# A change to a kernel

A Trainium2 kernel in raw Bass. Each change is traced through the code before it is run; then its result is given, and at the end why.

## The inputs

From the reference program:

~~~python
kernel_name = 'mk_conv_preact_d1_conv_nchw2048_r4_e35d4c'
_drawn_inputs = setup_inputs
def setup_inputs(seed: int=0):
    np.random.seed(seed)
    _w = jnp.asarray
    def _rec_inputs():
        import jax
        import jax.numpy as jnp
        _gk = jax.random.key(seed)
        x = -0.0004039 + 1 * jax.random.normal(jax.random.fold_in(_gk, 1), (4, 512, 32, 48), jnp.float32)
        return x
    x = _rec_inputs()
    def _L0_conv_setup():
        import jax, jax.numpy as jnp
        import numpy as np
        key = jax.random.key(seed)
        k1, k2, k3 = jax.random.split(key, 3)
        N, C, H, W = (4, 512, 32, 48)
        feature = jax.random.normal(k1, (N, C, H, W), dtype=jnp.float32)
        conv_w = jax.random.normal(k2, (C, C, 1, 9), dtype=jnp.float32) * 0.01
        conv_b = jax.random.normal(k3, (C,), dtype=jnp.float32) * 0.01
        prelu_a = jnp.asarray(0.25, dtype=jnp.float32)
        return {'feature': feature, 'conv_w': conv_w, 'conv_b': conv_b, 'prelu_a': prelu_a}
    _L0_conv_all = _L0_conv_setup()
    _L0_conv_in = {k: v for k, v in _L0_conv_all.items() if k in ('conv_w', 'conv_b', 'prelu_a')}
    del _L0_conv_all
    return {'x': x, 'L0_conv_conv_w': _L0_conv_in['conv_w'], 'L0_conv_conv_b': _L0_conv_in['conv_b'], 'L0_conv_prelu_a': _L0_conv_in['prelu_a']}
def setup_inputs(seed=0):
    import zlib
    import numpy as np
    out = dict(_drawn_inputs(seed))
    spreads = {}
    factors = {'L0_conv_conv_b': 8.0}
    for name, (base, spread) in spreads.items():
        noise = np.random.default_rng([zlib.crc32(name.encode()), seed]).standard_normal(out[name].shape)
        drawn = base * np.exp(spread * noise) if base else spread * noise
        out[name] = jnp.asarray(drawn.astype(out[name].dtype))
    for name, factor in factors.items():
        out[name] = (out[name] * factor).astype(out[name].dtype)
    return out
~~~

## The kernel

This version passes the check below.

~~~python
from contextlib import ExitStack
import concourse.bass as bass
from concourse import mybir
ALU = mybir.AluOpType
ACT = mybir.ActivationFunctionType
F32 = mybir.dt.float32
P = 128
GROUP = 16
EPS = 1e-5
UNITS = [(0, 0), (0, 1), (0, 2), (0, 3), (1, 0), (1, 1), (1, 2), (2, 0), (3, 0),
         (2, 1), (3, 1), (2, 2), (3, 2), (1, 3), (2, 3), (3, 3)]
FIRST = [[(0, 0), (0, 1)],
         [(1, 0), (2, 0), (0, 2), (0, 3), (1, 1), (1, 2)],
         [(3, 0), (2, 1), (3, 1), (2, 2), (3, 2), (1, 3), (2, 3), (3, 3)]]
ORDER = [("part", 0), ("whole", 0), ("part", 1), ("part", 2), ("whole", 1), ("whole", 2), ("part", 3), ("whole", 3)]
PIECES = {13: [16, 32], 14: [16, 32], 15: [16, 16, 8, 4, 4]}
BY_ACT = {**{b: 2 for b in (0, 1, 2, 4, 5, 6, 8, 9, 10, 12)}, 13: 0, 15: 0}
BATCHES = [(0, 0, 4), (1, 0, 4), (2, 0, 4), (3, 0, 3), (3, 3, 4)]
KEEP_UP = {(10, 0): 4, (12, 0): 3, (13, 1): 2, (14, 0): 2, (14, 1): 3, (15, 1): 2}
EARLY = 8
CHUNK = 4
LATER = 10
PER_STEP = 2
def scan_program(nc, x, w, par, out):
    KT, N, _, W, H = x.shape
    COLS = N * H
    FEAT = KT * COLS
    C = KT * P
    FWD = W - 1
    STEPS = 2 * FWD
    NBLK = KT * N
    BLK = W * H
    UNIT = 16
    FULL = UNIT * H
    assert KT == 4 and N == 4 and W == 48 and FEAT == FULL
    with ExitStack() as ctx:
        def sb(name, shape):
            return ctx.enter_context(nc.sbuf_tensor(name, shape, F32))
        def sem(name):
            return ctx.enter_context(nc.semaphore(name))
        xin = sb("xin", [P, KT, N, W, H])
        state = sb("state", [P, W, KT, COLS])
        w_t = sb("w_t", [P, KT, C])
        above = sb("above", [P, 2, KT, COLS])
        below = sb("below", [P, 2, KT, COLS])
        same_group = sb("same_group", [P, P])
        params = sb("params", [P, KT + 1])
        centre = sb("centre", [P, P])
        negative = sb("negative", [P, KT + 1])
        minus_half = sb("minus_half", [P, N])
        bstat = sb("bstat", [P, NBLK, 10, 3])
        chan = sb("chan", [P, KT, N, 2])
        dev = sb("dev", [P, KT, N])
        dev2 = sb("dev2", [P, KT, N])
        var_eps = sb("var_eps", [P, KT, N])
        mean = sb("mean", [P, KT, N])
        rstd = sb("rstd", [P, KT, N])
        psum = ctx.enter_context(nc.psum_tensor("psum", [P, 8, FULL], F32))
        gdev = psum[:, 5, P:P + 1]
        gmean = psum[:, 4, NBLK:2 * NBLK].rearrange("p (k n) -> p k n", k=KT)
        idle = psum[:, 5, 0:P]
        def gvar(t):
            k, n0, n1 = BATCHES[t]
            bank = 7 if t == len(BATCHES) - 1 else 6
            return psum[:, bank, k * N + n0:k * N + n1]
        def pieces(b):
            return PIECES.get(b, [W])
        x_loaded = [[sem(f"x_loaded{b}_{i}") for i in range(len(pieces(b)))] for b in range(NBLK)]
        w_loaded = [sem(f"w_loaded{k}") for k in range(KT)]
        params_loaded = sem("params_loaded")
        negated = sem("negated")
        counts_set = sem("counts_set")
        group_step = sem("group_step")
        group_made = sem("group_made")
        act_step = sem("act_step")
        act_stats = sem("act_stats")
        stats_done = sem("stats_done")
        chan_done = sem("chan_done")
        gmean_done = sem("gmean_done")
        dev_done = sem("dev_done")
        subtracted = sem("subtracted")
        centre_step = sem("centre_step")
        centre_made = sem("centre_made")
        dev2_done = sem("dev2_done")
        gvar_done = sem("gvar_done")
        var_done = sem("var_done")
        mean_kept = sem("mean_kept")
        rstd_done = sem("rstd_done")
        centred = sem("centred")
        early_done = sem("early_done")
        first_done = sem("first_done")
        norm_done = sem("norm_done")
        tile_done = sem("tile_done")
        above_done = sem("above_done")
        below_done = sem("below_done")
        part_done = sem("part_done")
        state_ready = sem("state_ready")
        out_ready = sem("out_ready")
        input_added = sem("input_added")
        early_stored = sem("early_stored")
        spare_ready = sem("spare_ready")
        stored = sem("stored")
        SROW, XROW = W * FEAT, NBLK * BLK
        def reg(eng, value, low, high):
            return value if isinstance(value, int) else eng.snap(value, min_val=low, max_val=high)
        def ready(eng, ap):
            eng.lower_ap(ap)
            return ap
        def state_tile(eng, step, o):
            return bass.AP(state, reg(eng, step * FEAT + o * COLS, 0, SROW - COLS), [[SROW, P], [1, COLS]])
        def state_step(eng, step):
            return bass.AP(state, reg(eng, step * FEAT, 0, SROW - FEAT), [[SROW, P], [H, NBLK], [1, H]])
        def xin_step(eng, step):
            return bass.AP(xin, reg(eng, step * H, 0, BLK - H), [[XROW, P], [BLK, NBLK], [1, H]])
        def source(j, forward):
            return j if forward else j * -1 + STEPS
        def target(j, forward):
            return j + 1 if forward else j * -1 + (STEPS - 1)
        def loop(eng, first, last, body):
            n = (last - first) // 2
            if n > 1:
                with eng.Fori(0, n) as turn:
                    for u in range(2):
                        body(turn * 2 + (first + u), (first + u) % 2)
                first += 2 * n
            for j in range(first, last):
                body(j, j % 2)
        def units(b):
            found = []
            begin = 0
            for i, size in enumerate(pieces(b)):
                for w0 in range(begin, begin + size, UNIT):
                    found.append((w0, min(w0 + UNIT, begin + size), i))
                begin += size
            return [(w0, w1, i, BY_ACT.get(b) == nth) for nth, (w0, w1, i) in enumerate(found)]
        def record(b, i):
            return sum(1 if by_act else 2 for _, _, _, by_act in units(b)[:i])
        def x_part(b, w0, w1):
            return xin[:, b // N, b % N, w0:w1, :].rearrange("p w h -> p (w h)")
        act_blocks = [b for b in range(NBLK) if any(u[3] for u in units(b))]
        spare = state[:, W - 1, :, :]
        block = ctx.enter_context(nc.Block())
        @block.sync
        def _(sp):
            for b in range(NBLK):
                w0 = 0
                for i, size in enumerate(pieces(b)):
                    sp.dma_start(xin[:, b // N, b % N, w0:w0 + size, :],
                                 x[b // N, b % N, :, w0:w0 + size, :]).then_inc(x_loaded[b][i], 16)
                    w0 += size
            for k in range(KT):
                sp.dma_start(w_t[:, k, :], w[k * P:(k + 1) * P, :]).then_inc(w_loaded[k], 16)
            for i in range(FWD - 1):
                step = W - 1 - i
                sp.wait_ge(out_ready, i + 1)
                sp.dma_start(out[step], state[:, step, :, :]).then_inc(early_stored if i == 0 else stored, 16)
            sp.wait_ge(spare_ready, 1)
            sp.dma_start(out[1], spare).then_inc(stored, 16)
            sp.wait_ge(state_ready, 4 * (STEPS - 1) + KT - 1)
            sp.dma_start(out[0, :, 0:KT - 1, :], state[:, 0, 0:KT - 1, :]).then_inc(stored, 16)
            sp.wait_ge(state_ready, 4 * STEPS)
            sp.dma_start(out[0, :, KT - 1, :], state[:, 0, KT - 1, :]).then_inc(stored, 16)
            sp.wait_ge(early_stored, 16)
            sp.wait_ge(stored, 16 * (FWD + 1))
        @block.tensor
        def _(pe):
            def group_means(t):
                k, n0, n1 = BATCHES[t]
                pe.wait_ge(chan_done, t + 1)
                if n1 - n0 == 1:
                    nc.tensor.matmul(gdev, centre[:, :], chan[:, k, n0:n1, 0], start=True, stop=True).then_inc(dev_done, 1)
                nc.tensor.matmul(gmean[:, k, n0:n1], same_group[:, :], chan[:, k, n0:n1, 0],
                                 start=True, stop=True).then_inc(gmean_done, 1)
                nc.tensor.matmul(gvar(t), same_group[:, :], chan[:, k, n0:n1, 1], start=True, stop=False)
            def group_variances(t):
                k, n0, n1 = BATCHES[t]
                pe.wait_ge(dev2_done, t + 1)
                nc.tensor.matmul(gvar(t), same_group[:, :], dev2[:, k, n0:n1],
                                 start=False, stop=True).then_inc(gvar_done, 1)
            def keep_up(b, i):
                pe.wait_ge(x_loaded[b][i], 16)
                with pe.Fori(0, KEEP_UP[b, i]):
                    for _ in range(2):
                        nc.tensor.matmul(idle, same_group[:, :], same_group[:, :], start=True, stop=True)
            def first_units(units):
                for k, o in units:
                    if (k, o) in ((0, 0), (1, 0), (2, 0)):
                        pe.wait_ge(w_loaded[k], 16)
                        pe.wait_ge(early_done, k * (EARLY // CHUNK) + 1)
                    if (k, o) == (KT - 1, 0):
                        pe.wait_ge(w_loaded[k], 16)
                        pe.wait_ge(first_done, 1)
                    mm = nc.tensor.matmul(psum[:, o, 0:COLS], w_t[:, k, o * P:(o + 1) * P], state[:, 0, k, :],
                                          start=k == 0, stop=k == KT - 1)
                    if k == KT - 1:
                        mm.then_inc(tile_done, 1)
            pe.wait_ge(group_made, 1)
            pe.wait_ge(centre_made, 1)
            for t in range(2):
                group_means(t)
                group_variances(t)
            keep_up(10, 0)
            group_means(2)
            group_variances(2)
            keep_up(12, 0)
            keep_up(13, 1)
            keep_up(14, 0)
            keep_up(14, 1)
            keep_up(15, 1)
            group_means(3)
            group_variances(3)
            first_units(FIRST[0])
            group_means(4)
            group_variances(4)
            first_units(FIRST[1])
            first_units(FIRST[2])
            def slot(forward):
                def body(j, par):
                    xs = [ready(pe, state_tile(pe, source(j, forward), k)) for k in range(KT)]
                    before = [reg(pe, j * 4 + (k - 3), 1, 4 * STEPS) for k in range(KT)]
                    seen = set()
                    for k, o in UNITS:
                        if k not in seen:
                            seen.add(k)
                            pe.wait_ge(state_ready, before[k])
                        mm = nc.tensor.matmul(psum[:, 4 * par + o, 0:COLS], w_t[:, k, o * P:(o + 1) * P],
                                              xs[k], start=k == 0, stop=k == 3)
                        if k == 3:
                            mm.then_inc(tile_done, 1)
                return body
            loop(pe, 1, FWD, slot(True))
            loop(pe, FWD, STEPS, slot(False))
        @block.scalar
        def _(act):
            act.dma_start(params[:, :], par[:, :]).then_inc(params_loaded, 16)
            act.wait_ge(counts_set, 1)
            junk = state[:, W - 1, :, :].rearrange("p k c -> p (k c)")
            done = 0
            for b in act_blocks:
                for i, (w0, w1, piece, by_act) in enumerate(units(b)):
                    if not by_act:
                        continue
                    rec = bstat[:, b, record(b, i), :]
                    act.wait_ge(x_loaded[b][piece], 16)
                    nc.scalar.activation(junk, x_part(b, w0, w1), ACT.Identity, scale=1.0 / FULL,
                                         accum_out=rec[:, 1:2]).then_inc(act_step, 1)
                    done += 1
                    act.wait_ge(act_step, done)
                    nc.scalar.activation(junk, x_part(b, w0, w1), ACT.Square, scale=-1.0, bias=rec[:, 1:2],
                                         accum_out=rec[:, 2:3]).then_inc(act_stats, 1)
                    act.wait_ge(act_stats, done)
            act.wait_ge(params_loaded, 16)
            nc.scalar.mul(negative[:, :], params[:, :], -1.0).then_inc(negated, 1)
            act.wait_ge(negated, 1)
            def body(j, par):
                nth = [reg(act, j * 4 + (o + 1), 1, 4 * STEPS) for o in range(KT)]
                for o in range(KT):
                    act.wait_ge(tile_done, nth[o])
                    z = psum[:, 4 * par + o, 0:COLS]
                    nc.scalar.activation(above[:, par, o, :], z, ACT.Relu, bias=params[:, o:o + 1],
                                         scale=1.0).then_inc(above_done, 1)
                    nc.scalar.activation(below[:, par, o, :], z, ACT.Relu, bias=negative[:, o:o + 1],
                                         scale=-1.0).then_inc(below_done, 1)
            loop(act, 0, STEPS, body)
        @block.vector
        def _(dve):
            def unit_stats(b, i):
                w0, w1, piece, _ = units(b)[i]
                dve.wait_ge(x_loaded[b][piece], 16)
                return nc.vector.bn_stats(bstat[:, b, record(b, i):record(b, i) + 2, :].rearrange("p r v -> p (r v)"),
                                          x_part(b, w0, w1))
            def block_stats(b, between=()):
                between = list(between)
                for i, u in enumerate(units(b)):
                    if not u[3]:
                        last = unit_stats(b, i)
                        if between:
                            between.pop(0)()
                last.then_inc(stats_done, 1)
            def channel_stats(b):
                dve.wait_ge(stats_done, b + 1)
                if b in act_blocks:
                    dve.wait_ge(act_stats, act_blocks.index(b) + 1)
                used = record(b, len(units(b)))
                return nc.vector.bn_aggr(chan[:, b // N, b % N, :],
                                         bstat[:, b, 0:used, :].rearrange("p r v -> p (r v)"))
            def deviations(t):
                k, n0, n1 = BATCHES[t]
                if n1 - n0 == 1:
                    dve.wait_ge(dev_done, 1)
                    nc.vector.tensor_scalar(dev2[:, k, n0:n1], gdev, gdev, None, ALU.mult).then_inc(dev2_done, 1)
                    dve.wait_ge(gmean_done, t + 1)
                else:
                    dve.wait_ge(gmean_done, t + 1)
                    nc.vector.tensor_tensor(dev[:, k, n0:n1], chan[:, k, n0:n1, 0], gmean[:, k, n0:n1],
                                            ALU.subtract).then_inc(subtracted, 1)
                    dve.wait_ge(subtracted, t + 1)
                    nc.vector.tensor_tensor(dev2[:, k, n0:n1], dev[:, k, n0:n1], dev[:, k, n0:n1],
                                            ALU.mult).then_inc(dev2_done, 1)
                nc.vector.tensor_copy(mean[:, k, n0:n1], gmean[:, k, n0:n1]).then_inc(mean_kept, 1)
            def variances(t):
                k, n0, n1 = BATCHES[t]
                dve.wait_ge(gvar_done, t + 1)
                nc.vector.tensor_scalar(var_eps[:, k, n0:n1], gvar(t), EPS, None, ALU.add).then_inc(var_done, 1)
            def normalise(n, k, w0, w1):
                return nc.vector.tensor_scalar(
                    state[:, w0:w1, k, n * H:(n + 1) * H], xin[:, k, n, w0:w1, :],
                    mean[:, k, n:n + 1], rstd[:, k, n:n + 1], ALU.subtract, ALU.mult)
            nc.vector.memset(bstat[:, :, :, :], float(FULL)).then_inc(counts_set, 1)
            nc.vector.memset(minus_half[:, :], -0.5).then_inc(counts_set, 1)
            dve.wait_ge(counts_set, 2)
            for b in range(NBLK - 1):
                t = b // N - 1
                block_stats(b, (lambda: deviations(t), lambda: variances(t)) if t >= 0 and b % N == 0 else ())
                if b % N != 0:
                    channel_stats(b - 1)
                if b % N == N - 1:
                    channel_stats(b).then_inc(chan_done, 1)
            b = NBLK - 1
            unit_stats(b, 1)
            channel_stats(b - 1).then_inc(chan_done, 1)
            unit_stats(b, 2)
            deviations(3)
            unit_stats(b, 3)
            variances(3)
            unit_stats(b, 4).then_inc(stats_done, 1)
            channel_stats(b).then_inc(chan_done, 1)
            deviations(4)
            dve.wait_ge(mean_kept, 4)
            dve.wait_ge(rstd_done, 4)
            for n in range(N - 1):
                normalise(n, KT - 1, 0, EARLY)
                if n == 0:
                    variances(4)
            dve.wait_ge(mean_kept, 5)
            dve.wait_ge(rstd_done, 5)
            normalise(3, 3, 0, 2).then_inc(first_done, 1)
            normalise(3, 3, 2, EARLY).then_inc(norm_done, 1)
            def slot(forward):
                def body(j, par):
                    sts = [ready(dve, state_tile(dve, target(j, forward), o)) for o in range(KT)]
                    nth = [reg(dve, j * 4 + (o + 1), 1, 4 * STEPS) for o in range(KT)]
                    def part(o):
                        dve.wait_ge(above_done, nth[o])
                        nc.vector.tensor_tensor(sts[o], above[:, par, o, :], sts[o], ALU.add).then_inc(part_done, 1)
                    def whole(o):
                        dve.wait_ge(part_done, nth[o])
                        dve.wait_ge(below_done, nth[o])
                        nc.vector.scalar_tensor_tensor(sts[o], below[:, par, o, :], negative[:, KT:KT + 1], sts[o],
                                                       ALU.mult, ALU.add).then_inc(state_ready, 1)
                    for what, o in ORDER:
                        (part if what == "part" else whole)(o)
                return body
            later = [(n, k, w0, w0 + LATER) for w0 in range(EARLY, W, LATER) for k in range(KT) for n in range(N)]
            assert (W - EARLY) % LATER == 0
            ahead = PER_STEP
            beside = -(-(len(later) - ahead) // PER_STEP)
            def normalise_more(first, last):
                for q, (n, k, w0, w1) in enumerate(later[first:last]):
                    ins = normalise(n, k, w0, w1)
                    if (first + q + 1) % NBLK == 0:
                        ins.then_inc(norm_done, 1)
            normalise_more(0, ahead)
            dve.wait_ge(norm_done, 1)
            dve.wait_ge(early_done, (KT - 1) * (EARLY // CHUNK))
            dve.wait_ge(negated, 1)
            for j in range(beside):
                if j + 1 >= EARLY and (j + 1 - EARLY) % LATER == 0:
                    chunks = 1 + (j + 1 - EARLY) // LATER
                    assert ahead + j * PER_STEP >= chunks * NBLK, "normalised too late"
                    dve.wait_ge(norm_done, 1 + chunks)
                slot(True)(j, j % 2)
                normalise_more(ahead + j * PER_STEP, ahead + (j + 1) * PER_STEP)
            dve.wait_ge(norm_done, 1 + len(later) // NBLK)
            loop(dve, beside, FWD, slot(True))
            def add_input(step):
                place = ready(dve, state_step(dve, step))
                return nc.vector.tensor_tensor(place, place, ready(dve, xin_step(dve, step)), ALU.add)
            def slot_out(j, par):
                slot(False)(j, par)
                add_input(source(j, False)).then_inc(out_ready, 1)
            add_input(0).then_inc(input_added, 1)
            dve.wait_ge(input_added, 1)
            loop(dve, FWD, STEPS - 1, slot_out)
            slot(False)(STEPS - 1, (STEPS - 1) % 2)
        @block.gpsimd
        def _(pool):
            groups = same_group[:, :].rearrange("p (a b) -> p a b", b=GROUP)
            nc.gpsimd.memset(same_group[:, :], 1.0 / GROUP).then_inc(group_step, 1)
            pool.wait_ge(group_step, 1)
            nc.gpsimd.affine_select(out=groups, in_=groups, compare_op=ALU.is_ge, fill=0.0, base=0,
                                    pattern=[[-GROUP, P // GROUP], [0, GROUP]],
                                    channel_multiplier=1).then_inc(group_step, 1)
            pool.wait_ge(group_step, 2)
            nc.gpsimd.affine_select(out=groups, in_=groups, compare_op=ALU.is_ge, fill=0.0, base=GROUP - 1,
                                    pattern=[[GROUP, P // GROUP], [0, GROUP]],
                                    channel_multiplier=-1).then_inc(group_made, 1)
            pool.wait_ge(group_made, 1)
            nc.gpsimd.tensor_scalar(centre[:, :], same_group[:, :], -1.0, None, ALU.mult).then_inc(centre_step, 1)
            pool.wait_ge(centre_step, 1)
            nc.gpsimd.affine_select(out=centre[:, :], in_=centre[:, :], compare_op=ALU.not_equal,
                                    fill=1.0 - 1.0 / GROUP, base=0, pattern=[[-1, P]],
                                    channel_multiplier=1).then_inc(centre_made, 1)
            pool.wait_ge(counts_set, 2)
            for t, (k, n0, n1) in enumerate(BATCHES):
                pool.wait_ge(var_done, t + 1)
                nc.gpsimd.tensor_tensor(rstd[:, k, n0:n1], var_eps[:, k, n0:n1], minus_half[:, n0:n1],
                                        ALU.pow).then_inc(rstd_done, 1)
                if k == KT - 1:
                    continue
                pool.wait_ge(mean_kept, t + 1)
                pool.wait_ge(rstd_done, t + 1)
                means, rstds = (v[:, k, :].unsqueeze(1).unsqueeze(3).to_broadcast([P, CHUNK, N, H]) for v in (mean, rstd))
                for c in range(EARLY // CHUNK):
                    steps = slice(c * CHUNK, (c + 1) * CHUNK)
                    to = state[:, steps, k, :].rearrange("p w (n h) -> p w n h", n=N)
                    nc.gpsimd.tensor_tensor(to, xin[:, k, :, steps, :].rearrange("p n w h -> p w n h"), means,
                                            ALU.subtract).then_inc(centred, 1)
                    pool.wait_ge(centred, t * (EARLY // CHUNK) + c + 1)
                    nc.gpsimd.tensor_tensor(to, to, rstds, ALU.mult).then_inc(early_done, 1)
            pool.wait_ge(early_stored, 16)
            pool.wait_ge(state_ready, 4 * (STEPS - 1))
            nc.gpsimd.tensor_tensor(spare.rearrange("p k (n h) -> p (k n) h", n=N), state_step(pool, 1),
                                    xin_step(pool, 1), ALU.add).then_inc(spare_ready, 1)
def kernel(**inputs):
    import numpy as np
    import concourse.bacc as bacc
    from concourse.bass_utils import run_bass_kernel_spmd
    x = np.asarray(inputs["x"])
    N, C, H, W = x.shape
    KT = C // P
    taps = np.asarray(inputs["L0_conv_conv_w"])
    bias = np.asarray(inputs["L0_conv_conv_b"]).reshape(KT, P).T
    slope = np.broadcast_to(np.asarray(inputs["L0_conv_prelu_a"]).reshape(1, 1), (P, 1))
    arrays = {
        "in_x": x.reshape(N, KT, P, H, W).transpose(1, 0, 2, 4, 3),
        "in_w": taps[:, :, 0, taps.shape[3] // 2].T,
        "in_par": np.concatenate([bias, slope], axis=1),
    }
    arrays = {name: np.ascontiguousarray(a) for name, a in arrays.items()}
    nc = bacc.Bacc("TRN2", target_bir_lowering=False, num_devices=1, dynamic_dma_scratch_size=1024)
    aps = [nc.dram_tensor(name, a.shape, mybir.dt.from_np(a.dtype), kind="ExternalInput").ap()
           for name, a in arrays.items()]
    out = nc.dram_tensor("out_y", (W, P, KT, N * H), F32, kind="ExternalOutput").ap()
    scan_program(nc, *aps, out)
    r = run_bass_kernel_spmd(nc, [arrays], core_ids=[0])
    y = r.results[0]["out_y"].reshape(W, P, KT, N, H)
    return np.ascontiguousarray(y.transpose(3, 2, 1, 4, 0).reshape(N, C, H, W))
~~~

## The check

Each version is built for the chip and then run in the instruction-level simulator with its race detector on. The run must end, and the outputs must be finite and agree with the reference within bounds. A version can fail by a data race, a semaphore race, a deadlock, NaN or inf, wrong values, a read of memory that it has not written, or a refusal by the build. The simulator fills memory that was never written with NaN and refuses most reads of bytes that still belong to an earlier tile.

## Change 1, to the kernel above

~~~diff
--- before.py
+++ after.py
@@ -9,18 +9,19 @@
 EPS = 1e-5
 UNITS = [(0, 0), (0, 1), (0, 2), (0, 3), (1, 0), (1, 1), (1, 2), (2, 0), (3, 0),
          (2, 1), (3, 1), (2, 2), (3, 2), (1, 3), (2, 3), (3, 3)]
-FIRST = [[(0, 0), (0, 1)],
-         [(1, 0), (2, 0), (0, 2), (0, 3), (1, 1), (1, 2)],
-         [(3, 0), (2, 1), (3, 1), (2, 2), (3, 2), (1, 3), (2, 3), (3, 3)]]
+FIRST = [[(0, 0), (1, 0), (2, 0), (0, 1), (0, 2), (0, 3)],
+         [(3, 0), (1, 1), (2, 1), (3, 1), (1, 2), (2, 2), (3, 2), (1, 3), (2, 3), (3, 3)]]
 ORDER = [("part", 0), ("whole", 0), ("part", 1), ("part", 2), ("whole", 1), ("whole", 2), ("part", 3), ("whole", 3)]
-PIECES = {13: [16, 32], 14: [16, 32], 15: [16, 16, 8, 4, 4]}
-BY_ACT = {**{b: 2 for b in (0, 1, 2, 4, 5, 6, 8, 9, 10, 12)}, 13: 0, 15: 0}
+PIECES = {13: [16, 32], 14: [32, 16], 15: [16, 16, 16]}
+BY_ACT = {**{b: (0, 32) for b in range(0, 12, 2)}, 13: (0, 16), 14: (32, 48)}
 BATCHES = [(0, 0, 4), (1, 0, 4), (2, 0, 4), (3, 0, 3), (3, 3, 4)]
-KEEP_UP = {(10, 0): 4, (12, 0): 3, (13, 1): 2, (14, 0): 2, (14, 1): 3, (15, 1): 2}
+KEEP_UP = {(9, 0): 8, (12, 0): 2, (13, 1): 2, (14, 0): 2, (14, 1): 2, (15, 0): 1}
+SPREAD = [32, 32, 32, 32, 64]
 EARLY = 8
 CHUNK = 4
+OWN = 3
 LATER = 10
-PER_STEP = 2
+PER_STEP = [3, 3, 2, 2, 2, 2]
 def scan_program(nc, x, w, par, out):
     KT, N, _, W, H = x.shape
     COLS = N * H
@@ -32,6 +33,7 @@
     BLK = W * H
     UNIT = 16
     FULL = UNIT * H
+    LAST = len(BATCHES) - 1
     assert KT == 4 and N == 4 and W == 48 and FEAT == FULL
     with ExitStack() as ctx:
         def sb(name, shape):
@@ -48,27 +50,31 @@
         centre = sb("centre", [P, P])
         negative = sb("negative", [P, KT + 1])
         minus_half = sb("minus_half", [P, N])
+        eps = sb("eps", [P, 1])
         bstat = sb("bstat", [P, NBLK, 10, 3])
         chan = sb("chan", [P, KT, N, 2])
-        dev = sb("dev", [P, KT, N])
         dev2 = sb("dev2", [P, KT, N])
         var_eps = sb("var_eps", [P, KT, N])
         mean = sb("mean", [P, KT, N])
         rstd = sb("rstd", [P, KT, N])
         psum = ctx.enter_context(nc.psum_tensor("psum", [P, 8, FULL], F32))
-        gdev = psum[:, 5, P:P + 1]
-        gmean = psum[:, 4, NBLK:2 * NBLK].rearrange("p (k n) -> p k n", k=KT)
         idle = psum[:, 5, 0:P]
+        def spread(t, bank, at):
+            k, n0, n1 = BATCHES[t]
+            return psum[:, bank, at:at + (n1 - n0) * SPREAD[t]].rearrange("p (n r) -> p n r", n=n1 - n0)
+        def gmean(t):
+            return spread(t, 4, 0)
+        def gdev(t):
+            return spread(t, 5 if t == LAST else 4, P)
         def gvar(t):
-            k, n0, n1 = BATCHES[t]
-            bank = 7 if t == len(BATCHES) - 1 else 6
-            return psum[:, bank, k * N + n0:k * N + n1]
+            return spread(t, 7 if t == LAST else 6, 0)
         def pieces(b):
             return PIECES.get(b, [W])
         x_loaded = [[sem(f"x_loaded{b}_{i}") for i in range(len(pieces(b)))] for b in range(NBLK)]
         w_loaded = [sem(f"w_loaded{k}") for k in range(KT)]
         params_loaded = sem("params_loaded")
         negated = sem("negated")
+        counts_step = sem("counts_step")
         counts_set = sem("counts_set")
         group_step = sem("group_step")
         group_made = sem("group_made")
@@ -78,12 +84,12 @@
         chan_done = sem("chan_done")
         gmean_done = sem("gmean_done")
         dev_done = sem("dev_done")
-        subtracted = sem("subtracted")
         centre_step = sem("centre_step")
         centre_made = sem("centre_made")
         dev2_done = sem("dev2_done")
         gvar_done = sem("gvar_done")
         var_done = sem("var_done")
+        last_var_done = sem("last_var_done")
         mean_kept = sem("mean_kept")
         rstd_done = sem("rstd_done")
         centred = sem("centred")
@@ -128,11 +134,17 @@
         def units(b):
             found = []
             begin = 0
+            mine = BY_ACT.get(b, (0, 0))
             for i, size in enumerate(pieces(b)):
-                for w0 in range(begin, begin + size, UNIT):
-                    found.append((w0, min(w0 + UNIT, begin + size), i))
+                w0 = begin
                 begin += size
-            return [(w0, w1, i, BY_ACT.get(b) == nth) for nth, (w0, w1, i) in enumerate(found)]
+                while w0 < begin:
+                    by_act = w0 == mine[0] and mine[1] > 0
+                    w1 = mine[1] if by_act else w0 + UNIT
+                    assert w1 <= begin
+                    found.append((w0, w1, i, by_act))
+                    w0 = w1
+            return found
         def record(b, i):
             return sum(1 if by_act else 2 for _, _, _, by_act in units(b)[:i])
         def x_part(b, w0, w1):
@@ -154,7 +166,7 @@
                 step = W - 1 - i
                 sp.wait_ge(out_ready, i + 1)
                 sp.dma_start(out[step], state[:, step, :, :]).then_inc(early_stored if i == 0 else stored, 16)
-            sp.wait_ge(spare_ready, 1)
+            sp.wait_ge(spare_ready, KT)
             sp.dma_start(out[1], spare).then_inc(stored, 16)
             sp.wait_ge(state_ready, 4 * (STEPS - 1) + KT - 1)
             sp.dma_start(out[0, :, 0:KT - 1, :], state[:, 0, 0:KT - 1, :]).then_inc(stored, 16)
@@ -164,18 +176,26 @@
             sp.wait_ge(stored, 16 * (FWD + 1))
         @block.tensor
         def _(pe):
+            def spread_over(t, values):
+                k, n0, n1 = BATCHES[t]
+                return values[:, k, n0:n1].unsqueeze(2).to_broadcast([P, n1 - n0, SPREAD[t]])
             def group_means(t):
-                k, n0, n1 = BATCHES[t]
                 pe.wait_ge(chan_done, t + 1)
-                if n1 - n0 == 1:
-                    nc.tensor.matmul(gdev, centre[:, :], chan[:, k, n0:n1, 0], start=True, stop=True).then_inc(dev_done, 1)
-                nc.tensor.matmul(gmean[:, k, n0:n1], same_group[:, :], chan[:, k, n0:n1, 0],
-                                 start=True, stop=True).then_inc(gmean_done, 1)
-                nc.tensor.matmul(gvar(t), same_group[:, :], chan[:, k, n0:n1, 1], start=True, stop=False)
+                means = spread_over(t, chan[:, :, :, 0])
+                if t < LAST:
+                    if t > 0:
+                        pe.wait_ge(mean_kept, t)
+                    nc.tensor.matmul(gmean(t), same_group[:, :], means, start=True, stop=True)
+                nc.tensor.matmul(gdev(t), centre[:, :], means, start=True, stop=True).then_inc(dev_done, 1)
+                if 0 < t < LAST:
+                    pe.wait_ge(var_done, t)
+                nc.tensor.matmul(gvar(t), same_group[:, :], spread_over(t, chan[:, :, :, 1]), start=True, stop=False)
+                if t == LAST:
+                    pe.wait_ge(mean_kept, t)
+                    nc.tensor.matmul(gmean(t), same_group[:, :], means, start=True, stop=True).then_inc(gmean_done, 1)
             def group_variances(t):
-                k, n0, n1 = BATCHES[t]
                 pe.wait_ge(dev2_done, t + 1)
-                nc.tensor.matmul(gvar(t), same_group[:, :], dev2[:, k, n0:n1],
+                nc.tensor.matmul(gvar(t), same_group[:, :], spread_over(t, dev2),
                                  start=False, stop=True).then_inc(gvar_done, 1)
             def keep_up(b, i):
                 pe.wait_ge(x_loaded[b][i], 16)
@@ -184,12 +204,12 @@
                         nc.tensor.matmul(idle, same_group[:, :], same_group[:, :], start=True, stop=True)
             def first_units(units):
                 for k, o in units:
-                    if (k, o) in ((0, 0), (1, 0), (2, 0)):
+                    if o == 0:
                         pe.wait_ge(w_loaded[k], 16)
-                        pe.wait_ge(early_done, k * (EARLY // CHUNK) + 1)
-                    if (k, o) == (KT - 1, 0):
-                        pe.wait_ge(w_loaded[k], 16)
-                        pe.wait_ge(first_done, 1)
+                        if k < KT - 1:
+                            pe.wait_ge(early_done, k * (EARLY // CHUNK) + 1)
+                        else:
+                            pe.wait_ge(first_done, 1)
                     mm = nc.tensor.matmul(psum[:, o, 0:COLS], w_t[:, k, o * P:(o + 1) * P], state[:, 0, k, :],
                                           start=k == 0, stop=k == KT - 1)
                     if k == KT - 1:
@@ -199,21 +219,16 @@
             for t in range(2):
                 group_means(t)
                 group_variances(t)
-            keep_up(10, 0)
+            keep_up(9, 0)
             group_means(2)
             group_variances(2)
-            keep_up(12, 0)
-            keep_up(13, 1)
-            keep_up(14, 0)
-            keep_up(14, 1)
-            keep_up(15, 1)
-            group_means(3)
-            group_variances(3)
+            for b, i in ((12, 0), (13, 1), (14, 0), (14, 1), (15, 0)):
+                keep_up(b, i)
+            for t in (3, 4):
+                group_means(t)
+                group_variances(t)
             first_units(FIRST[0])
-            group_means(4)
-            group_variances(4)
             first_units(FIRST[1])
-            first_units(FIRST[2])
             def slot(forward):
                 def body(j, par):
                     xs = [ready(pe, state_tile(pe, source(j, forward), k)) for k in range(KT)]
@@ -233,24 +248,42 @@
         @block.scalar
         def _(act):
             act.dma_start(params[:, :], par[:, :]).then_inc(params_loaded, 16)
-            act.wait_ge(counts_set, 1)
-            junk = state[:, W - 1, :, :].rearrange("p k c -> p (k c)")
-            done = 0
-            for b in act_blocks:
-                for i, (w0, w1, piece, by_act) in enumerate(units(b)):
-                    if not by_act:
-                        continue
-                    rec = bstat[:, b, record(b, i), :]
-                    act.wait_ge(x_loaded[b][piece], 16)
-                    nc.scalar.activation(junk, x_part(b, w0, w1), ACT.Identity, scale=1.0 / FULL,
-                                         accum_out=rec[:, 1:2]).then_inc(act_step, 1)
-                    done += 1
-                    act.wait_ge(act_step, done)
-                    nc.scalar.activation(junk, x_part(b, w0, w1), ACT.Square, scale=-1.0, bias=rec[:, 1:2],
-                                         accum_out=rec[:, 2:3]).then_inc(act_stats, 1)
-                    act.wait_ge(act_stats, done)
+            act.wait_ge(counts_set, 4)
+            junk = state[:, W - 2:W, :, :].rearrange("p w k c -> p (w k c)")
+            def unit_stats(nth):
+                b = act_blocks[nth]
+                i, (w0, w1, piece, _) = next((i, u) for i, u in enumerate(units(b)) if u[3])
+                rec = bstat[:, b, record(b, i), :]
+                size = (w1 - w0) * H
+                act.wait_ge(x_loaded[b][piece], 16)
+                nc.scalar.activation(junk[:, 0:size], x_part(b, w0, w1), ACT.Identity, scale=1.0 / size,
+                                     accum_out=rec[:, 1:2]).then_inc(act_step, 1)
+                act.wait_ge(act_step, nth + 1)
+                nc.scalar.activation(junk[:, 0:size], x_part(b, w0, w1), ACT.Square, scale=-1.0, bias=rec[:, 1:2],
+                                     accum_out=rec[:, 2:3]).then_inc(act_stats, 1)
+                act.wait_ge(act_stats, nth + 1)
+            def group_values(t):
+                k, n0, n1 = BATCHES[t]
+                act.wait_ge(dev_done, t + 1)
+                nc.scalar.activation(dev2[:, k, n0:n1], gdev(t)[:, :, 0], ACT.Square).then_inc(dev2_done, 1)
+                nc.scalar.activation(mean[:, k, n0:n1], gmean(t)[:, :, 0], ACT.Identity).then_inc(mean_kept, 1)
+                act.wait_ge(gvar_done, t + 1)
+                nc.scalar.activation(var_eps[:, k, n0:n1], gvar(t)[:, :, 0], ACT.Identity,
+                                     bias=eps[:, 0:1]).then_inc(var_done, 1)
+            unit_stats(0)
             act.wait_ge(params_loaded, 16)
             nc.scalar.mul(negative[:, :], params[:, :], -1.0).then_inc(negated, 1)
+            unit_stats(1)
+            unit_stats(2)
+            group_values(0)
+            unit_stats(3)
+            unit_stats(4)
+            group_values(1)
+            unit_stats(5)
+            group_values(2)
+            unit_stats(6)
+            unit_stats(7)
+            group_values(3)
             act.wait_ge(negated, 1)
             def body(j, par):
                 nth = [reg(act, j * 4 + (o + 1), 1, 4 * STEPS) for o in range(KT)]
@@ -269,13 +302,10 @@
                 dve.wait_ge(x_loaded[b][piece], 16)
                 return nc.vector.bn_stats(bstat[:, b, record(b, i):record(b, i) + 2, :].rearrange("p r v -> p (r v)"),
                                           x_part(b, w0, w1))
-            def block_stats(b, between=()):
-                between = list(between)
+            def block_stats(b):
                 for i, u in enumerate(units(b)):
                     if not u[3]:
                         last = unit_stats(b, i)
-                        if between:
-                            between.pop(0)()
                 last.then_inc(stats_done, 1)
             def channel_stats(b):
                 dve.wait_ge(stats_done, b + 1)
@@ -284,58 +314,40 @@
                 used = record(b, len(units(b)))
                 return nc.vector.bn_aggr(chan[:, b // N, b % N, :],
                                          bstat[:, b, 0:used, :].rearrange("p r v -> p (r v)"))
-            def deviations(t):
-                k, n0, n1 = BATCHES[t]
-                if n1 - n0 == 1:
-                    dve.wait_ge(dev_done, 1)
-                    nc.vector.tensor_scalar(dev2[:, k, n0:n1], gdev, gdev, None, ALU.mult).then_inc(dev2_done, 1)
-                    dve.wait_ge(gmean_done, t + 1)
-                else:
-                    dve.wait_ge(gmean_done, t + 1)
-                    nc.vector.tensor_tensor(dev[:, k, n0:n1], chan[:, k, n0:n1, 0], gmean[:, k, n0:n1],
-                                            ALU.subtract).then_inc(subtracted, 1)
-                    dve.wait_ge(subtracted, t + 1)
-                    nc.vector.tensor_tensor(dev2[:, k, n0:n1], dev[:, k, n0:n1], dev[:, k, n0:n1],
-                                            ALU.mult).then_inc(dev2_done, 1)
-                nc.vector.tensor_copy(mean[:, k, n0:n1], gmean[:, k, n0:n1]).then_inc(mean_kept, 1)
-            def variances(t):
-                k, n0, n1 = BATCHES[t]
-                dve.wait_ge(gvar_done, t + 1)
-                nc.vector.tensor_scalar(var_eps[:, k, n0:n1], gvar(t), EPS, None, ALU.add).then_inc(var_done, 1)
             def normalise(n, k, w0, w1):
                 return nc.vector.tensor_scalar(
                     state[:, w0:w1, k, n * H:(n + 1) * H], xin[:, k, n, w0:w1, :],
                     mean[:, k, n:n + 1], rstd[:, k, n:n + 1], ALU.subtract, ALU.mult)
-            nc.vector.memset(bstat[:, :, :, :], float(FULL)).then_inc(counts_set, 1)
-            nc.vector.memset(minus_half[:, :], -0.5).then_inc(counts_set, 1)
-            dve.wait_ge(counts_set, 2)
-            for b in range(NBLK - 1):
-                t = b // N - 1
-                block_stats(b, (lambda: deviations(t), lambda: variances(t)) if t >= 0 and b % N == 0 else ())
+            dve.wait_ge(counts_set, 4)
+            for b in range(NBLK - 2):
+                block_stats(b)
                 if b % N != 0:
                     channel_stats(b - 1)
                 if b % N == N - 1:
                     channel_stats(b).then_inc(chan_done, 1)
             b = NBLK - 1
+            block_stats(b - 1)
+            channel_stats(b - 2)
+            unit_stats(b, 0)
             unit_stats(b, 1)
             channel_stats(b - 1).then_inc(chan_done, 1)
-            unit_stats(b, 2)
-            deviations(3)
-            unit_stats(b, 3)
-            variances(3)
-            unit_stats(b, 4).then_inc(stats_done, 1)
+            unit_stats(b, 2).then_inc(stats_done, 1)
             channel_stats(b).then_inc(chan_done, 1)
-            deviations(4)
-            dve.wait_ge(mean_kept, 4)
-            dve.wait_ge(rstd_done, 4)
-            for n in range(N - 1):
-                normalise(n, KT - 1, 0, EARLY)
-                if n == 0:
-                    variances(4)
-            dve.wait_ge(mean_kept, 5)
-            dve.wait_ge(rstd_done, 5)
-            normalise(3, 3, 0, 2).then_inc(first_done, 1)
-            normalise(3, 3, 2, EARLY).then_inc(norm_done, 1)
+            k, n = KT - 1, N - 1
+            dve.wait_ge(dev_done, LAST + 1)
+            nc.vector.tensor_scalar(dev2[:, k, n:N], gdev(LAST)[:, :, 0], gdev(LAST)[:, :, 0], None,
+                                    ALU.mult).then_inc(dev2_done, 1)
+            dve.wait_ge(gmean_done, 1)
+            nc.vector.tensor_copy(mean[:, k, n:N], gmean(LAST)[:, :, 0]).then_inc(mean_kept, 1)
+            dve.wait_ge(gvar_done, LAST + 1)
+            nc.vector.tensor_scalar(var_eps[:, k, n:N], gvar(LAST)[:, :, 0], EPS, None,
+                                    ALU.add).then_inc(last_var_done, 1)
+            dve.wait_ge(mean_kept, LAST + 1)
+            dve.wait_ge(rstd_done, LAST)
+            for m in range(n):
+                normalise(m, k, 0, OWN)
+            dve.wait_ge(rstd_done, LAST + 1)
+            normalise(n, k, 0, OWN).then_inc(first_done, 1)
             def slot(forward):
                 def body(j, par):
                     sts = [ready(dve, state_tile(dve, target(j, forward), o)) for o in range(KT)]
@@ -353,25 +365,28 @@
                 return body
             later = [(n, k, w0, w0 + LATER) for w0 in range(EARLY, W, LATER) for k in range(KT) for n in range(N)]
             assert (W - EARLY) % LATER == 0
-            ahead = PER_STEP
-            beside = -(-(len(later) - ahead) // PER_STEP)
+            per_step = list(PER_STEP)
+            while sum(per_step) < len(later):
+                per_step.append(2)
+            beside = len(per_step)
             def normalise_more(first, last):
                 for q, (n, k, w0, w1) in enumerate(later[first:last]):
                     ins = normalise(n, k, w0, w1)
                     if (first + q + 1) % NBLK == 0:
                         ins.then_inc(norm_done, 1)
-            normalise_more(0, ahead)
-            dve.wait_ge(norm_done, 1)
+            dve.wait_ge(first_done, 1)
             dve.wait_ge(early_done, (KT - 1) * (EARLY // CHUNK))
             dve.wait_ge(negated, 1)
             for j in range(beside):
+                if j + 1 == OWN:
+                    dve.wait_ge(early_done, (KT - 1) * (EARLY // CHUNK) + 1)
                 if j + 1 >= EARLY and (j + 1 - EARLY) % LATER == 0:
                     chunks = 1 + (j + 1 - EARLY) // LATER
-                    assert ahead + j * PER_STEP >= chunks * NBLK, "normalised too late"
-                    dve.wait_ge(norm_done, 1 + chunks)
+                    assert sum(per_step[:j]) >= chunks * NBLK, "normalised too late"
+                    dve.wait_ge(norm_done, chunks)
                 slot(True)(j, j % 2)
-                normalise_more(ahead + j * PER_STEP, ahead + (j + 1) * PER_STEP)
-            dve.wait_ge(norm_done, 1 + len(later) // NBLK)
+                normalise_more(sum(per_step[:j]), sum(per_step[:j + 1]))
+            dve.wait_ge(norm_done, len(later) // NBLK)
             loop(dve, beside, FWD, slot(True))
             def add_input(step):
                 place = ready(dve, state_step(dve, step))
@@ -385,6 +400,11 @@
             slot(False)(STEPS - 1, (STEPS - 1) % 2)
         @block.gpsimd
         def _(pool):
+            nc.gpsimd.memset(bstat[:, :, :, :], float(FULL)).then_inc(counts_step, 1)
+            pool.wait_ge(counts_step, 1)
+            nc.gpsimd.memset(bstat[:, 0:12:2, 0, 0:1], float(2 * FULL)).then_inc(counts_set, 2)
+            nc.gpsimd.memset(minus_half[:, :], -0.5).then_inc(counts_set, 1)
+            nc.gpsimd.memset(eps[:, :], EPS).then_inc(counts_set, 1)
             groups = same_group[:, :].rearrange("p (a b) -> p a b", b=GROUP)
             nc.gpsimd.memset(same_group[:, :], 1.0 / GROUP).then_inc(group_step, 1)
             pool.wait_ge(group_step, 1)
@@ -401,27 +421,39 @@
             nc.gpsimd.affine_select(out=centre[:, :], in_=centre[:, :], compare_op=ALU.not_equal,
                                     fill=1.0 - 1.0 / GROUP, base=0, pattern=[[-1, P]],
                                     channel_multiplier=1).then_inc(centre_made, 1)
-            pool.wait_ge(counts_set, 2)
-            for t, (k, n0, n1) in enumerate(BATCHES):
-                pool.wait_ge(var_done, t + 1)
+            pool.wait_ge(counts_set, 4)
+            def scale(t):
+                k, n0, n1 = BATCHES[t]
+                pool.wait_ge(*((last_var_done, 1) if t == LAST else (var_done, t + 1)))
                 nc.gpsimd.tensor_tensor(rstd[:, k, n0:n1], var_eps[:, k, n0:n1], minus_half[:, n0:n1],
                                         ALU.pow).then_inc(rstd_done, 1)
-                if k == KT - 1:
-                    continue
+            def normalise(k, w0, w1, nth):
+                steps = slice(w0, w1)
+                to = state[:, steps, k, :].rearrange("p w (n h) -> p w n h", n=N)
+                means, rstds = (v[:, k, :].unsqueeze(1).unsqueeze(3).to_broadcast([P, w1 - w0, N, H]) for v in (mean, rstd))
+                nc.gpsimd.tensor_tensor(to, xin[:, k, :, steps, :].rearrange("p n w h -> p w n h"), means,
+                                        ALU.subtract).then_inc(centred, 1)
+                pool.wait_ge(centred, nth)
+                nc.gpsimd.tensor_tensor(to, to, rstds, ALU.mult).then_inc(early_done, 1)
+            nth = 0
+            for t in range(KT - 1):
+                scale(t)
                 pool.wait_ge(mean_kept, t + 1)
                 pool.wait_ge(rstd_done, t + 1)
-                means, rstds = (v[:, k, :].unsqueeze(1).unsqueeze(3).to_broadcast([P, CHUNK, N, H]) for v in (mean, rstd))
                 for c in range(EARLY // CHUNK):
-                    steps = slice(c * CHUNK, (c + 1) * CHUNK)
-                    to = state[:, steps, k, :].rearrange("p w (n h) -> p w n h", n=N)
-                    nc.gpsimd.tensor_tensor(to, xin[:, k, :, steps, :].rearrange("p n w h -> p w n h"), means,
-                                            ALU.subtract).then_inc(centred, 1)
-                    pool.wait_ge(centred, t * (EARLY // CHUNK) + c + 1)
-                    nc.gpsimd.tensor_tensor(to, to, rstds, ALU.mult).then_inc(early_done, 1)
+                    nth += 1
+                    normalise(t, c * CHUNK, (c + 1) * CHUNK, nth)
+            scale(LAST - 1)
+            scale(LAST)
+            pool.wait_ge(mean_kept, LAST + 1)
+            pool.wait_ge(rstd_done, LAST + 1)
+            normalise(KT - 1, OWN, EARLY, nth + 1)
             pool.wait_ge(early_stored, 16)
-            pool.wait_ge(state_ready, 4 * (STEPS - 1))
-            nc.gpsimd.tensor_tensor(spare.rearrange("p k (n h) -> p (k n) h", n=N), state_step(pool, 1),
-                                    xin_step(pool, 1), ALU.add).then_inc(spare_ready, 1)
+            for o in range(KT):
+                pool.wait_ge(state_ready, 4 * (STEPS - 2) + o + 1)
+                nc.gpsimd.tensor_tensor(spare[:, o, :].rearrange("p (n h) -> p n h", n=N),
+                                        state[:, 1, o, :].rearrange("p (n h) -> p n h", n=N),
+                                        xin[:, o, :, 1, :], ALU.add).then_inc(spare_ready, 1)
 def kernel(**inputs):
     import numpy as np
     import concourse.bacc as bacc
~~~

### Trace

1. Hunks, in order.
   - Constants: FIRST in two lists, PIECES, BY_ACT as step ranges, KEEP_UP, SPREAD, OWN, PER_STEP as a list.
   - Buffers: `eps` added, `dev` removed. `gmean/gdev` become functions and `gvar` is rewritten, over PSUM banks 4, 5, 6 and 7.
   - Semaphores: `counts_step` and `last_var_done` added, `subtracted` removed.
   - `units` rewritten; SP waits `spare_ready` for KT.
   - PE: broadcast moving operands, new waits on `mean_kept` and `var_done`, new order.
   - ACT: two-step junk, interleaved `unit_stats`/`group_values`.
   - DVE: group work kept only for the last batch, shorter early normalise, `per_step` schedule.
   - Pool: takes the memsets, normalises k=3 steps 3 to 7, and writes `spare` per tile.

2. Units and records. For block 0, (0,32) is ACT's and (32,48) is DVE's. Block 13 gives ACT (0,16); block 14 gives ACT (32,48) in piece 1; block 15 has three DVE units. Each `w1 <= begin`. `act_blocks` = 0, 2, 4, 6, 8, 10, 13, 14: eight entries, matching `unit_stats(0..7)`. ACT's record is 0 for the even blocks, with count 1024 from `bstat[:, 0:12:2, 0, 0:1]`, and `scale=1.0/size` uses size 32*32=1024. Block 13 (record 0) and block 14 (record 4) keep 512 for 16*32 elements. Block 14 uses five of ten records. Counts and sizes agree.

3. Initial fills. Are counts in place before `bn_aggr` or ACT's writes? The first memset raises `counts_step`; the second waits for it, then adds 2; `minus_half` and `eps` add 1 each. Value 4 needs all three, whatever order they complete in, and ACT, DVE and Pool all wait for 4. An increment of 2 by a compute instruction is new. The Trainium skill summarises compute semaphores as going by 1, set against DMA's 16; no printed line shows a builder refusing 2. A small doubt stays here.

4. Junk. `state[:, W-2:W]` holds 2*512=1024 elements, enough for the largest unit. ACT waits `act_step` and `act_stats` after each write. Could DVE's normalise of steps 38 to 47 overlap it? `channel_stats(14)` waits `act_stats` 8 first. Pool touches only steps 0 to 7 early, and `spare` at the end. Ordered.

5. Bank 4 over the batches. For t=0, gmean fills columns 0:128 and gdev 128:256. ACT waits `dev_done` 1; matmuls complete in program order, so gmean has landed too. The second `start=True` clears written-bits only, and the Trainium skill's PSUM page says the data stay; neither result accumulates. For t=1 PE waits `mean_kept` 1 before rewriting bank 4; dev2's read was covered by the `dev2_done` wait in `group_variances(0)`. For t=3 the width is 96. For t=4 gdev goes to bank 5 and gmean to bank 4 only after `mean_kept` 4. No collision.

6. Banks 5, 6 and 7. `gvar(t)` starts in bank 6 after `var_done` t, so ACT has finished reading the previous one. Nothing else starts in bank 6 between the opening matmul and `start=False`. Batch 4 uses bank 7, so bank 6 stays free for ACT's read of batch 3. `idle` in bank 5 precedes gdev(4) on PE. DVE reads bank 5 while PE writes 7 and 4. Slot 1 rewrites banks 4 to 7 only after `state_ready`, which follows DVE's last reads. Clear.

7. Shared semaphores. `mean_kept` and `dev2_done` get four increments from ACT and a fifth from DVE. Could DVE's satisfy a wait meant for ACT? DVE's dev2 follows `dev_done` 5, which PE issues after `group_variances(3)` waited `dev2_done` 4. DVE's `mean_kept` follows `gmean_done`, issued after PE waited `mean_kept` 4. The increments are causally ordered. `var_done` is ACT's alone; the last batch has `last_var_done`.

8. Deadlock. ACT enters `group_values(0)` after stats 0 to 2; batch 0 needs blocks 0 and 2, stats 0 and 1. Batch 1 needs stats 2 and 3, with 0 to 4 done. Batch 2 needs 4 and 5, done; batch 3 needs 6 and 7, done. DVE's statistics wait for no group result, so `chan_done` advances. At the tail, stats(14) precedes `channel_stats(14)`, giving 4, and block 15 gives 5. Pool's `scale(4)` waits only on DVE's `last_var_done`, which precedes DVE's wait on `rstd_done`. No cycle.

9. Operands. ACT reads strided fp32 from PSUM; `bias=eps[:, 0:1]` is filled under `counts_set`. The last `tensor_scalar` has one PSUM tensor and one PSUM pointer scalar, which the skill's PSUM page exempts from the one-input limit. Each matmul output is at most 128 columns with a broadcast moving side, all in SBUF. The centre matrix gives chan minus group mean, so the squared deviation is unchanged in meaning.

10. First matmuls. FIRST covers all 16 pairs. The o=0 pair comes first for each k, carrying the weight wait and `early_done` 1, 3, 5 or `first_done`. Closings run o=0,1,2,3, matching `tile_done`. DVE's three earlier normalises precede the incrementing one on a strict FIFO.

11. Early steps of k=3. DVE writes steps 0 to 2; Pool writes 3 to 7, raising `early_done` to 7. Slots j=0 and 1 target steps 1 and 2. At j=2 `j + 1 == OWN` waits for 7. Pool's chain waits `mean_kept` 5 and `rstd_done` 5, not slots. `centred` reaches 7, equal to nth+1. Other k are held by `early_done` 6.

12. Later normalise. 64 pieces; the schedule sums to 14 over six entries plus 25 twos = 64, so `beside` = 31. j=7: sum 16 against 16, wait `norm_done` 1. j=17: 36 against 32. j=27: 56 against 48. After j=30, wait 4, before step 38 at j=37. The exact tie at j=7 holds because the sixteenth piece is issued after slot 6.

13. Tail. Slot j=92 targets step 1, and ORDER finishes tiles 0 to 3 in order, giving 4*92+o+1. Pool's wait is `4 * (STEPS - 2) + o + 1`, the same. Does DVE write step 1 afterwards? `add_input(source(92))` is step 2 and slot 93 writes step 0. `spare` waits `early_stored` 16, and SP waits four increments. Closed.

14. Weighing. No ordering or arithmetic fault appears. The riskiest new access is PE's reuse of bank 4 across batches, closed by `pe.wait_ge(mean_kept, t)`. Residual doubt is the builder's view of the increment of 2 and the broadcast operands. A pass is forecast.

Verdict before the run: it passes the check (chance of passing: 84 in 100).

### Result

The version passed the check. It also gave the right result on a Trainium2 chip.

## Why change 1 passed

A near version failed with a semaphore race:

~~~text
SemaphoreRace: DVE (I-801) increments semaphore 140:var_done from 4 to 5 and is not ordered after Pool (I-1855)'s wait for it >= 4, which can be met by Activation (I-628) (incremented it to 4) and also by this update: on hardware the wait may pass after either.
~~~

From that version to this one:

~~~diff
--- before.py
+++ after.py
@@ -90,4 +90,5 @@
         gvar_done = sem("gvar_done")
         var_done = sem("var_done")
+        last_var_done = sem("last_var_done")
         mean_kept = sem("mean_kept")
         rstd_done = sem("rstd_done")
@@ -340,5 +341,6 @@
             nc.vector.tensor_copy(mean[:, k, n:N], gmean(LAST)[:, :, 0]).then_inc(mean_kept, 1)
             dve.wait_ge(gvar_done, LAST + 1)
-            nc.vector.tensor_scalar(var_eps[:, k, n:N], gvar(LAST)[:, :, 0], EPS, None, ALU.add).then_inc(var_done, 1)
+            nc.vector.tensor_scalar(var_eps[:, k, n:N], gvar(LAST)[:, :, 0], EPS, None,
+                                    ALU.add).then_inc(last_var_done, 1)
             dve.wait_ge(mean_kept, LAST + 1)
             dve.wait_ge(rstd_done, LAST)
@@ -423,5 +425,5 @@
             def scale(t):
                 k, n0, n1 = BATCHES[t]
-                pool.wait_ge(var_done, t + 1)
+                pool.wait_ge(*((last_var_done, 1) if t == LAST else (var_done, t + 1)))
                 nc.gpsimd.tensor_tensor(rstd[:, k, n0:n1], var_eps[:, k, n0:n1], minus_half[:, n0:n1],
                                         ALU.pow).then_inc(rstd_done, 1)
~~~

The place most easily broken is the fifth variance. ACT raises `var_done` for batches 0 to 3; DVE handles the last batch. In the near version DVE also raised `var_done`, to 5. DVE's add waits `gvar_done` 5. PE reaches that without waiting for ACT's fourth variance: `if 0 < t < LAST: pe.wait_ge(var_done, t)` stops at value 3. So DVE's increment could land while ACT's was pending, bringing the count to 4. Pool's `scale(3)` would then go on to read `var_eps` of batch 3, which ACT may not have written. That consequence was not run; the message states the rule, that the wait may pass after either update.

This version gives DVE its own `last_var_done`, and Pool waits `(last_var_done, 1) if t == LAST else (var_done, t + 1)`. Every increment of `var_done` is now ACT's, so value 4 means batch 3.

`mean_kept` and `dev2_done` still mix ACT and DVE safely. PE waits `mean_kept` 4 before the matmul that raises `gmean_done`, and `dev2_done` 4 before the one that brings `dev_done` to 5; DVE waits for those. Here the order comes from the code.

The trace in hindsight. The forecast was right. Step 7 decided it: it asked whether DVE's increment could satisfy a wait meant for ACT, traced `mean_kept` and `dev2_done` through PE, and closed `var_done` as "ACT's alone". It did not say why that semaphore, unlike the other two, needed the split: PE has no wait for `var_done` 4. Step 14 ranked bank 4 as riskiest, while the near run points at `var_done`. Recounted numbers agree: 14 plus 25 twos is 64, `beside` is 31, and 4*92+o+1 matches Pool's wait. The result settles the doubts over an increment of 2 and the broadcast operands, both accepted by the build, and the chip run gave the right result.

To carry over. When a change moves one batch's step to another engine, check for each shared semaphore whether the new engine's increment is ordered after the old engine's last one or after each wait for the earlier count; if a wait chain gives neither order, a wait for the earlier count can be met by the wrong increment.
